# A change to a kernel

A Trainium2 kernel in raw Bass. Each change is traced through the code before it is run; then its result is given, and at the end why.

## The inputs

From the reference program:

~~~python
kernel_name = 'mk_early_fusion_d1_tok_img512_r4_da2f59'
~~~

The reference program's inputs, by name, type and shape:

~~~text
x: float32 [128, 3, 196, 196]
txt: float32 [128, 128, 128]
L0_tok_W: float32 [128, 588]
L0_tok_b: float32 [128]
L0_tok_token: float32 [1, 128]
L0_tok_pos: float32 [197, 128]
L0_attn_Wk: float32 [128, 32]
L0_attn_bk: float32 [32]
L0_attn_Wq: float32 [128, 32]
L0_attn_bq: float32 [32]
L0_attn_Wv: float32 [128, 128]
L0_attn_bv: float32 [128]
L0_attn_set_weights: float32 [4]
L0_attn_pos_freqs: float32 [8]
L0_attn_Wg: float32 [128, 128]
L0_attn_bg: float32 [128]
L0_attn_pos_weight: float32 [1]
L0_attn_Wo: float32 [128, 128]
L0_attn_bo: float32 [128]
L0_ffn_gate_w: float32 [64, 128]
L0_ffn_w1: float32 [64, 128, 64]
L0_ffn_w3: float32 [64, 128, 64]
L0_ffn_w2: float32 [64, 64, 128]
L0_ffn_sw1: float32 [128, 128]
L0_ffn_sw3: float32 [128, 128]
L0_ffn_sw2: float32 [128, 128]
~~~

## The kernel

This version passes the check below. Parts that the changes do not touch are left out, as marked.

~~~python
from contextlib import ExitStack
import numpy as np
import concourse.bass as bass
from concourse import mybir
F32 = mybir.dt.float32
BF16 = mybir.dt.bfloat16
I32 = mybir.dt.int32
U32 = mybir.dt.uint32
ALU = mybir.AluOpType
ACT = mybir.ActivationFunctionType
AX = mybir.AxisListType
B, C, H, G = 128, 3, 196, 14
P = H // G
D = 128
NIMG = G * G + 1
NTXT = 128
L = NIMG + NTXT
# ... lines 18 to 20 left out
PAIRS = B // 2
TILE = 128
TILES = [(0, TILE), (TILE, NIMG - TILE), (NIMG, NTXT)]
NT = len(TILES)
T1 = TILES[1][1]
BELOW = [L - i * TILE for i in range(NT)]
BEGIN = [sum(BELOW[0:i]) for i in range(NT + 1)]
CP = C * P
XW = G * H
PATCHES = G * G
CHUNKS = [(0, 5), (5, 5), (10, 4)]
COPIES = 3
SHIFT = 5
KROWS = COPIES * CP
# ... lines 35 to 38 left out
SPARE = 4 * TILE
# ... lines 40 to 51 left out
for _n, _w in (("ident", 128), ("pos", L), ("tok", 2 * NT), ("sel", SETS), ("query", 1), ("key", 1), ("delta", 2), ("dpos", 1),
# ... lines 53 to 57 left out
def constants():
# ... lines 59 to 63 left out
    put("ident", np.eye(128))
# ... lines 65 to 68 left out
    q1 = np.arange(TILE, L)[None, :]
    m1 = p + TILE <= q1
    q2 = np.arange(2 * TILE, L)[None, :]
    m2 = (p + NIMG <= q2) & (p + NIMG >= 2 * TILE)
    mask = np.concatenate([m0, m1, m2], 1).astype(np.float32)
    n = np.concatenate([invn[:, i * TILE:L] for i in range(NT)], 1)
# ... lines 75 to 83 left out
    put("dump", TOKENS + p + TILE * np.arange(4)[None, :])
    put("empty", TOKENS + (8 * p + np.arange(8)[None, :]) % SPARE)
    return t
BEHIND = 2
class Pair:
    def __init__(self, c):
        self.c = c
    def back(self, n):
        return Pair(self.c - n)
    @property
    def u(self):
        return self.c % 2
    @property
    def x(self):
        return self.c % 4
    def runs(self, more=0):
        return 0 <= self.c < PAIRS + more
    def count(self):
        return self.c + 1
    def uses(self, of):
        return self.c // of + 1
LATER = tuple(range(8, PAIRS, 11))[0:5]
def later(pair):
# ... lines 107 to 112 stand in the diff
def wait(eng, sem, pair, back):
    q = pair.back(back)
    if q.runs():
        eng.wait_ge(sem, q.count())
def wait_dma(eng, sems, pair, each, back=0):
    q = pair.back(back)
    if q.runs():
        n = len(sems)
        eng.wait_ge(sems[q.c % n], q.uses(n) * (16 * each))
class Experts:
    def __init__(self, j, m):
        self.j, self.m = j, m
    def number(self):
        return self.j * 4 + self.m
    def next(self):
        return Experts(self.j, self.m + 1)
    @property
    def u(self):
        return self.m % 2
    @property
# ... lines 133 to 139 left out
def wait_expert(eng, sem, pair, back=0, each=1):
    n = pair.number() + (1 - back)
    if not pair.fixed() or n > 0:
        eng.wait_ge(sem, n * each)
def is_first(pair):
    return pair.fixed() and pair.number() == 0
def is_last(pair):
    return pair.fixed() and pair.number() == E // 2 - 1
def program(nc, t, out, slots_d):
    ctx = ExitStack()
    with ctx:
# ... lines 151 to 160 left out
        ident = cst("ident")
        w_tok = sb("w_tok", [KROWS, SHIFT, D])
# ... lines 163 to 165 left out
        pos_t = sb("pos_t", [D, NIMG])
# ... lines 167 to 177 left out
        sw1 = sb("sw1", [D, D])
        sw3 = sb("sw3", [D, D])
# ... lines 180 to 192 left out
        img = sb("img", [128, 2 * XW + XW + 2 * 2 * SHIFT * PATCHES])
        raw = img[0:2 * CP, 0:2 * XW].rearrange("p (u w) -> p u w", u=2)
        cols = img[0:2 * CP, 2 * XW:3 * XW].rearrange("p (b t) -> p b t", b=P)
        xk = img[0:KROWS, 3 * XW:].rearrange("p (u s m t) -> p u s m t", u=2, s=2, m=SHIFT)
        h_t = sb("h_t", [D, 2, 2 * TILE])
# ... lines 198 to 221 left out
        x2_t = sb("x2_t", [D, 2, L])
# ... lines 223 to 227 left out
        both = sb("both", [128, 2 * NT + 1, E], BF16)
# ... lines 229 to 244 left out
        sl = sb("sl", [D, 2, L])
        su = sb("su", [D, 2, L])
# ... lines 247 to 252 left out
        x2_l = sb("x2_l", [D, len(LATER), 2, L])
        rows_l = sb("rows_l", [128, len(LATER) - 1, 2 * NT, D])
        def rows_of(i):
            if i < len(LATER) - 1:
# ... lines 257 to 259 left out
        def columns_of(pair):
            return x2_l[:, LATER.index(pair.c)] if later(pair) else x2_t
# ... lines 262 to 273 left out
        xe_t = part(2, 4 * TILE)
# ... lines 275 to 287 left out
        emate = sb("emate", [128, 4])
        ekept = sb("ekept", [128, 4])
        edump = sb("edump", [128, 4])
        emove = sb("emove", [128, 4])
        etokf = sb("etokf", [128, 2, 4])
        etok = sb("etok", [128, 4, 4], I32)
        ye = part(4, 4, D)
        ysum = part(4, 4, D)
        mate = sb("mate", [128, 4, 4, CAP])
        bank = ctx.enter_context(nc.psum_tensor("bank", [128, 8, 512], F32))
        s_const, s_wload, s_init, s_small = sem("s_const"), sem("s_wload"), sem("s_init"), sem("s_small")
        s_zero = sem("s_zero")
        l_rows, l_f1, l_f3, l_sl = sem("l_rows"), sem("l_f1"), sem("l_f3"), sem("l_sl")
        l_su, l_o, l_fin, l_store = sem("l_su"), sem("l_o"), sem("l_fin"), sem("l_store")
        s_late, s_wtok = sem("s_late"), sem("s_wtok")
        s_pre_v, s_pre_a, s_pre_p, s_pre_pe = sem("s_pre_v"), sem("s_pre_a"), sem("s_pre_p"), sem("s_pre_pe")
        s_setup, s_mask, s_wraw = sem("s_setup"), sem("s_mask"), sem("s_wraw")
        s_xin, s_txt, s_store = sems("s_xin"), sems("s_txt"), sems("s_store")
        s_scat = [sem(f"s_scat{x}") for x in range(4)]
        s_spread = [sems(f"s_spread{n}") for n in range(COPIES)]
# ... lines 308 to 314 stand in the diff
        enames = """e_tr e_xt e_z e_silu e_g e_y0 e_sel e_wd e_wm e_w e_cur e_ya e_yb e_comb e_sum
            e_rows e_prep e_psum e_same e_pm e_place e_mate e_mt e_kept e_move e_tok""".split()
        X = {n: sem(n) for n in enames}
        e_load = [sem(f"e_load{i}") for i in range(4)]
        e_add = sems("e_add")
        block = ctx.enter_context(nc.Block())
        N_W = 5
        N_SMALL = 4
        N_LATE = 4 + 2 + 6 + 3
        def first_columns(eng, n):
            b0, count = CHUNKS[n]
            return eng.tensor_copy(cols[:, b0:b0 + count, :], raw[:, 0, :].rearrange("p (t b) -> p b t", b=P)[:, b0:b0 + count, :])
        colr = lambda n: t[n].rearrange("(h o) -> h o", o=1)
        row = lambda n, w: t[n].rearrange("(o h) -> o h", o=1).to_broadcast([128, w])
        @block.sync
        def _(sp):
            def empty_slots(n):
                pieces = SLOTS // 1024
                if n == 0:
                    sp.wait_ge(s_pre_p, 3)
# ... lines 335 to 350 left out
            def text(q):
                wait(sp, S["v_hb"], q, 2)
                txt = t["txt"][2 * q.c:2 * q.c + 2]
                sp.dma_start(h[:, q.u, :, 2, :], txt.rearrange("s p d -> p s d")).then_inc(s_txt[q.u], 16)
            def spread(q, n):
                b0, nb = CHUNKS[n]
                for i in range(2):
                    sp.dma_start(xk[n * CP:(n + 1) * CP, q.u, i, 0:nb, :], cols[i * CP:(i + 1) * CP, b0:b0 + nb, :])\
# ... lines 359 to 368 left out
            def store(q):
                sp.wait_ge(S["v_fin"], q.count())
# ... lines 371 to 374 left out
            def load_later():
                sp.wait_ge(s_init, 16 * (SLOTS // 1024 + 1))
                for i, c in enumerate(LATER):
# ... lines 378 to 380 left out
                    for x, (t0, _) in enumerate(TILES):
                        sp.dma_start(f[:, x], o[t0:t0 + TILE]).then_inc(l_rows, 16)
            def body(k):
                n3 = k.back(-3)
                n2 = k.back(-2)
                n1 = k.back(-1)
                p3 = k.back(3)
                if n1.runs():
                    if not first(n1):
# ... lines 390 to 398 left out
                if n2.runs():
                    if not first(n2):
                        spread_2(n2)
                    if not first(n2):
                        spread_1(n2)
                    if not first(n2):
# ... lines 405 to 411 left out
            sp.dma_start(pos_raw[:, 0, :], t["L0_tok_pos"][0:TILE, :]).then_inc(s_wload, 16)
            sp.dma_start(pos_raw[0:T1, 1, :], t["L0_tok_pos"][TILE:NIMG, :]).then_inc(s_wload, 16)
# ... lines 414 to 453 left out
        def _(pool):
# ... lines 455 to 462 left out
            pool.wait_ge(s_const, 16)
            g.tensor_copy(init_rows[:, :, T_COL], cst("empty")).then_inc(s_pre_p, 1)
            pool.wait_ge(s_pre_p, 3)
            def rstd(q):
                pool.wait_ge(S["v_ve"], q.count())
                half = 0 if q.runs() else 2 * NT
                g.tensor_tensor(out=rs[:, q.u, half:], in0=ve[:, q.u, half:], in1=neg_half[:, half:], op=ALU.pow).then_inc(S["p_rs"], 1)
            def ready(q):
                if first(q):
                    pool.wait_ge(s_init, 16 * (SLOTS // 1024 + 1))
                pool.wait_ge(S["v_slot"], q.count())
            def scatter(q, part):
                i = part % NT
                nt = TILES[i][1]
                for r in range(TOPK):
                    g.indirect_dma_start(
                        out=slots_d, out_offset=bass.IndirectOffsetOnAxis(
                            ap=slot[0:nt, q.x, r, part:part + 1], axis=0),
                        in_=xs[0:nt, q.x, part, :], in_offset=None, bounds_check=SLOTS - 1,
# ... lines 482 to 487 stand in the diff
                    scatter(p8, 0)
                    scatter(p8, 1)
                    scatter(p8, 2)
                if p4.runs(BEHIND):
                    rstd(p4)
# ... lines 493 to 498 stand in the diff
                pool.wait_ge(s_store[u], 16 * NT * (PAIRS // 2))
            pool.wait_ge(l_store, 16 * NT * len(LATER))
            last_row = pool.to_reg(TOKENS + SPARE - 1)
            def add(q):
                for e, ready in enumerate(("e_ya", "e_yb")):
                    wait_expert(pool, X[ready], q)
                    wait_expert(pool, e_add[e], q, 1, 32)
                    for m in (2 * e, 2 * e + 1):
                        g.indirect_dma_start(
                            out=out, out_offset=bass.IndirectOffsetOnAxis(ap=etok[:, q.load, m:m + 1], axis=0),
                            in_=ysum[:, q.load, m, :], in_offset=None, bounds_check=last_row,
                            compute_op=ALU.add).then_inc(e_add[e], 16)
            expert_pairs(pool, add)
            for e in range(2):
                pool.wait_ge(e_add[e], (E // 2) * 32)
        @block.scalar
        def _(act):
            a = nc.scalar
            def turn_columns(q, n):
# ... lines 518 to 537 left out
            def late_loads():
# ... lines 539 to 543 left out
                for name, dst in (("L0_attn_Wv", wv), ("L0_attn_Wg", wg), ("L0_attn_Wo", wo), ("L0_ffn_sw1", sw1),
                                  ("L0_ffn_sw3", sw3), ("L0_ffn_sw2", sw2)):
# ... lines 546 to 554 left out
            for i in range(2):
                act.dma_start(xk[CP:2 * CP, 0, i, 0:count, :], cols[i * CP:(i + 1) * CP, b0:b0 + count, :]).then_inc(s_spread[1][0], 16)
# ... lines 557 to 567 left out
            def normal_2(z):
                act.wait_ge(S["v_nb"], z.back(-BEHIND).count())
                wait_dma(act, s_scat, z, 4 * NT, 4)
                m = z.back(-BEHIND)
# ... lines 572 to 587 left out
            def shared_silu(z):
                act.wait_ge(S["pe_f1a"], z.count())
                if later(z):
                    a.activation(sl[:, 0, 0:TILE], bank[:, 0, 0:TILE], ACT.Silu).then_inc(S["a_sl"], 1)
                else:
                    a.activation(sl[:, :, :], bank[:, 0:2, 0:L], ACT.Silu).then_inc(S["a_sl"], 1)
            def columns_1(k):
                act.wait_ge(S["pe_tx"], k.count())
                if first(k):
# ... lines 597 to 602 left out
            def angles(k):
                act.wait_ge(S["pe_k"], k.count())
                a.activation(ph_t[:, :], bank[:, 3, 0:L], ACT.Tanh, bias=bkq[:, :]).then_inc(S["a_th"], 1)
            def distance(k):
                act.wait_ge(S["a_th"], k.count())
# ... lines 608 to 621 left out
            def gate(k):
                act.wait_ge(S["pe_g"], k.count())
                wait(act, S["v_u"], k, 1)
                a.activation(gt[:, :, :], bank[:, 4:6, 0:L], ACT.Tanh, bias=bg_half[:, :], scale=0.5)\
                    .then_inc(S["a_g"], 1)
# ... lines 627 to 630 left out
            def body(k):
                n1 = k.back(-1)
                p1 = k.back(1)
                p2 = k.back(2)
                p3 = k.back(3)
                p4 = k.back(4)
# ... lines 637 to 641 left out
                if p2.runs():
                    weighted_halves(p2)
# ... lines 644 to 673 left out
            def store_later(i):
                act.wait_ge(l_fin, i + 1)
                c = LATER[i]
# ... lines 677 to 680 left out
            for i in range(len(LATER)):
                act.wait_ge(l_f1, i + 1)
                if i == 0:
                    act.wait_ge(S["v_fin"], PAIRS)
                else:
                    act.wait_ge(l_su, i)
                a.activation(sl[:, :, :], bank[:, 1:3, 0:L], ACT.Silu).then_inc(l_sl, 1)
                if i > 1:
                    store_later(i - 2)
            for i in range(len(LATER) - 2, len(LATER)):
# ... lines 691 to 700 left out
        def _(pe):
            mm = nc.tensor.matmul
            tr = nc.tensor.transpose
            pe.wait_ge(s_const, 16)
            pe.wait_ge(s_pre_v, 1)
            for m in range(SHIFT):
                ins = tr(bank[0:KROWS, (4, 6)[m // 4], (m % 4) * D:(m % 4 + 1) * D], w_pad[:, m, :], ident)
            ins.then_inc(s_pre_pe, 1)
            pe.wait_ge(s_wload, 16 * N_W)
            tr(bank[:, 0, 0:TILE], pos_raw[:, 0, :], ident)
            tr(bank[:, 0, TILE:NIMG], pos_raw[0:T1, 1, :], ident[0:T1, 0:T1])
            tr(bank[:, 1, 0:E], gate_raw[:, :], ident[0:E, 0:E]).then_inc(s_pre_pe, 1)
            def position_products():
                pe.wait_ge(s_pre_a, 3)
                mm(bank[:, 2, 0:L], feat[:, 0:TILE], feat[:, :], start=True, stop=True)
                mm(bank[:, 7, 0:L - TILE], feat[:, TILE:2 * TILE], feat[:, TILE:L], start=True, stop=False,
                   skip_group_check=True)
                mm(bank[:, 7, BELOW[1]:BELOW[1] + BELOW[2]], feat[:, NIMG:L], feat[:, 2 * TILE:L], start=False, stop=True,
                   skip_group_check=True).then_inc(s_pre_pe, 1)
            def token(k):
# ... lines 721 to 732 stand in the diff
                pe.wait_ge(S["v_v"], y.count())
                for s in range(2):
                    ins = mm(bank[:, 4 + s, 0:L], wg[:, :], x_t[:, s, :], start=True, stop=True)
                ins.then_inc(S["pe_g"], 1)
            def token_rows(k):
                pe.wait_ge(S["v_ht"], k.count())
                for s in range(2):
                    for i in range(2):
# ... lines 741 to 750 stand in the diff
                ins.then_inc(S["pe_o"], 1)
            def scores(y):
                pe.wait_ge(S["a_qs"], y.count())
                pe.wait_ge(S["v_w"], y.count())
                wait(pe, S["a_sl"], y, 2)
                for i, (t0, _) in enumerate(TILES):
                    for s in range(2):
                        r = slice(64 * s, 64 * s + 64)
                        b = (6, 1)[s]
                        at = 0 if i < 2 else BELOW[1]
                        dst = bank[:, b + (i > 0), at:at + BELOW[i]]
                        ins = mm(dst, kq[r, y.u, 0, t0:t0 + TILE], kq[r, y.u, 1, i * TILE:L], start=(i < 2), stop=(i != 1),
                                 skip_group_check=True)
                ins.then_inc(S["pe_sc"], 1)
            def counts(w):
                pe.wait_ge(S["v_bp"], w.count())
                flat = both[:, :, :].rearrange("p t e -> p (t e)")
                n = 2 * NT + 1
                mm(bank[:, 0, 0:n * E], below[:, :], flat, start=True, stop=False)
                halves = bank[:, 0, 0:2 * NT * E].rearrange("p (j i e) -> p j i e", i=2, e=E)
                mm(halves[:, :, 1, :], ones[:, :], both[:, 0:2 * NT, :].rearrange("p (j i) e -> p j i e", i=2)[:, :, 0, :],
                   start=False, stop=False)
                for j in range(NT):
                    c = 2 * j + 2
                    ins = mm(bank[:, 0, c * E:n * E], ones[:, :], two[:, j:j + 1, :].to_broadcast([128, n - c, E]),
                             start=False, stop=(j == NT - 1))
                ins.then_inc(S["pe_pf"], 1)
            def position_out(y, s):
                for i in range(NT):
                    ins = mm(bank[:, 6 + s, i * TILE:L], v[:, y.u, s, i, :], pos_a[:, BEGIN[i]:BEGIN[i + 1]],
                             start=(i == 0), stop=(i == NT - 1))
                ins.then_inc(S[f"pe_pa{s}"], 1)
            def position_out_0(y):
                wait(pe, S["a_lg"], y, 2)
                position_out(y, 0)
            def position_out_1(y):
                position_out(y, 1)
            def phase_out(y, s):
                flat = a_t[:, s].rearrange("p a l -> p (a l)")
                for i in range(NT):
                    ins = mm(bank[:, 6 + s, i * TILE:L], v[:, y.u, s, i, :], flat[:, BEGIN[i]:BEGIN[i + 1]],
                             start=(i == 0), stop=(i == NT - 1))
                ins.then_inc(S[f"pe_ta{s}"], 1)
            def phase_out_0(y):
                pe.wait_ge(S["v_ma"], y.count())
                phase_out(y, 0)
            def phase_out_1(y):
                phase_out(y, 1)
            def transpose_2(z):
                pe.wait_ge(S["a_x2"], z.count())
                wait(pe, S["a_xt"], z, -2)
                for s in range(2):
                    for i, (t0, nt) in enumerate(TILES):
# ... lines 804 to 832 stand in the diff
                if first(k):
                    pe.wait_ge(s_setup, 1)
                for s in range(2):
                    for i, (t0, nt) in enumerate(TILES):
                        ins = tr(bank[:, 1 + s, t0:t0 + nt], xh[0:nt, s * NT + i, :], ident[0:nt, 0:nt])
                ins.then_inc(S["pe_tx"], 1)
            def logit_rows(z):
                pe.wait_ge(S["a_lgt"], z.count())
                for i, (t0, _) in enumerate(TILES):
                    ins = tr(bank[:, 6, i * TILE:(i + 1) * TILE], lg_t[:, t0:t0 + TILE], ident)
                ins.then_inc(S["pe_lg"], 1)
            def project(y):
                pe.wait_ge(S["v_tot"], y.count())
                for s in range(2):
                    for i, (t0, _) in enumerate(TILES):
                        ins = mm(bank[:, s, i * D:(i + 1) * D], tot[:, s, t0:t0 + TILE], wo[:, :], start=True, stop=True)
                ins.then_inc(S["pe_wo"], 1)
            def values(k):
                pe.wait_ge(S["a_xt"], k.count())
                wait(pe, S["v_fin"], k, 3)
                for s in range(2):
                    for i, (t0, _) in enumerate(TILES):
                        ins = mm(bank[:, 4 + s, i * D:(i + 1) * D], x_t[:, s, t0:t0 + TILE], wv[:, :], start=True, stop=True)
                ins.then_inc(S["pe_v"], 1)
            def angles(k):
                wait(pe, S["a_h"], k, -1)
                for s in range(2):
                    ins = mm(bank[64 * s:64 * s + 64, 3, 0:L], wkq[:, :], x_t[:, s, :], start=True, stop=True)
                ins.then_inc(S["pe_k"], 1)
            def body(k):
                p1 = k.back(1)
                p2 = k.back(2)
                p3 = k.back(3)
                p4 = k.back(4)
                if p3.runs():
                    project(p3)
                if p4.runs():
                    logit_rows(p4)
# ... lines 871 to 888 stand in the diff
                    counts(p4)
                    shared_out(p4)
                if k.runs():
                    token_rows(k)
                if p1.runs():
                    transpose_1(p1)
                if p2.runs():
                    phase_out_0(p2)
                    phase_out_1(p2)
                if p3.runs():
                    transpose_2(p3)
                if p1.runs():
                    values(p1)
                    angles(p1)
                if p3.runs():
                    logits(p3)
            steps(body, 0, 4)
            def later_hidden(i):
                if i == 0:
                    pe.wait_ge(S["a_lgt"], PAIRS)
                    pe.wait_ge(S["v_fin"], PAIRS)
                else:
                    pe.wait_ge(l_sl, i)
                for s in range(2):
                    ins = mm(bank[:, 1 + s, 0:L], sw1[:, :], x2_l[:, i, s, :], start=True, stop=True)
# ... lines 914 to 916 left out
                for s in range(2):
                    ins = mm(bank[:, 3 + s, 0:L], sw3[:, :], x2_l[:, i, s, :], start=True, stop=True)
                ins.then_inc(l_f3, 1)
            def later_out(i):
# ... lines 921 to 925 left out
                for s in range(2):
                    for x, (t0, _) in enumerate(TILES):
                        ins = mm(bank[:, 6 + s, x * D:(x + 1) * D], su[:, s, t0:t0 + TILE], sw2[:, :], start=True, stop=True)
                ins.then_inc(l_o, 1)
            later_hidden(0)
            for i in range(1, len(LATER)):
                later_hidden(i)
                later_out(i - 1)
            later_out(len(LATER) - 1)
            pe.wait_ge(l_fin, len(LATER))
            def turn(q):
                pe.wait_ge(e_load[q.load], (q.j + (q.m // 4 + 1)) * 64)
                wait_expert(pe, X["e_xt"], q, 2)
                for i in range(4):
                    ins = tr(bank[:, q.u, i * TILE:(i + 1) * TILE], rows[:, q.load, i, 0:D], ident)
                ins.then_inc(X["e_tr"], 1)
            def hidden(q):
                wait_expert(pe, X["e_xt"], q)
                wait_expert(pe, X["e_g"], q, 2)
                for i in range(2):
                    for e in range(2):
                        ins = mm(bank[64 * e:64 * e + 64, 2 + q.u, i * CAP:(i + 1) * CAP],
# ... lines 948 to 950 left out
            def result(q):
# ... lines 952 to 955 left out
                for i in range(2):
                    for e in range(2):
                        r = slice(64 * e, 64 * e + 64)
                        ins = mm(bank[:, 4 + 2 * e + q.u, i * D:(i + 1) * D], ge[r, q.u, i * TILE:(i + 1) * TILE],
                                 w2[r, q.load, :], start=True, stop=True)
                ins.then_inc(X["e_y0"], 1)
            def combine(q, back):
                u, b = (q.m - back) % 2, (q.m - back) % 4
                wait_expert(pe, X["e_mt"], q, back)
                wait_expert(pe, X["e_tok"], q, back)
                wait_expert(pe, X["e_yb"], q, back + 2)
                wait_expert(pe, X["e_ya"], q, back + 1)
                last = is_last(q) and back == 0
                for e, to in ((0, 6 + u), (1, 4 + (1 - u)))[0:1 if last else 2]:
                    for i in range(2):
                        for m in (2 * e, 2 * e + 1):
                            ins = mm(bank[:, to, CAP + i * D:CAP + (i + 1) * D], mate[:, b, m, i * TILE:(i + 1) * TILE],
# ... lines 973 to 989 left out
        def _(dve):
            vv = nc.vector
            TS, TT, STT = vv.tensor_scalar, vv.tensor_tensor, vv.scalar_tensor_tensor
# ... lines 993 to 998 left out
            vv.memset(h_t[:, :, NIMG:2 * TILE], 0.0)
# ... lines 1000 to 1020 left out
            for m in range(SHIFT):
                ins = vv.tensor_copy(w_tok[:, m, :], bank[0:KROWS, (4, 6)[m // 4], (m % 4) * D:(m % 4 + 1) * D])
            ins.then_inc(s_wtok, 1)
            dve.wait_ge(s_pre_pe, 2)
            TS(pos_t[:, 1:NIMG], bank[:, 0, 1:NIMG], b_col[:, :], None, ALU.add)
            for s in range(2):
                TS(h_t[:, s, 0:1], bank[:, 0, 0:1], tok_col[:, :], None, ALU.add)
# ... lines 1028 to 1032 left out
            link(TS(ph[:, 0, :], l_row, freq[:, :], TWO_PI, ALU.mult, ALU.mult))
            link(TS(ph[:, 1, :], ph[:, 0, :], float(1 / (2 * np.pi)), None, ALU.mult))
            link(TS(ph[:, 2, :], ph[:, 1, :], ROUND, None, ALU.add))
            link(TS(ph[:, 1, :], ph[:, 2, :], -ROUND, None, ALU.add))
            link(STT(ph[:, 2, :], ph[:, 1, :], -TP1, ph[:, 0, :], ALU.mult, ALU.add))
            link(STT(ph[:, 3, :], ph[:, 1, :], -TP2, ph[:, 2, :], ALU.mult, ALU.add))
            link(STT(ph[:, 2, :], ph[:, 1, :], -TP3, ph[:, 3, :], ALU.mult, ALU.add))
            link(TS(ph[:, 0, :], ph[:, 2, :], cst("dpos", 40), None, ALU.subtract))
            link(STT(ph[:, 3, :], ph[:, 0, :], -1.0, ph[:, 0, :], ALU.mult, ALU.max))
            link(TS(ph[:, 2, :], ph[:, 3, :], -1.0, float(np.pi / 2), ALU.mult, ALU.add))
# ... lines 1043 to 1045 left out
            link(TS(setx[:, 2 * SETS:3 * SETS], setx[:, SETS:2 * SETS], wcol[:, 3:4], None, ALU.mult))
            link(TT(setx[:, 3 * SETS:4 * SETS], setx[:, 2 * SETS:3 * SETS], cst("sel"), ALU.mult))
# ... lines 1048 to 1050 left out
            def finish_setup():
# ... lines 1052 to 1054 left out
                TS(bg_half[:, :], bg_col[:, :], 0.5, None, ALU.mult)
                dve.wait_ge(s_pre_pe, 3)
                link(STT(pos_a[:, 0:L], bank[:, 2, 0:L], wcol[:, 6:7], cst("maskn")[:, 0:L], ALU.mult, ALU.mult))
                link(STT(pos_a[:, L:], bank[:, 7, 0:BELOW[1] + BELOW[2]], wcol[:, 6:7], cst("maskn")[:, L:], ALU.mult, ALU.mult))
                vv.memset(wcol[:, 7:8], 0.0).then_inc(s_setup, 1)
            def moments(q):
                wait(dve, S["v_st1"], q, 0)
                wait(dve, S["v_st2"], q, 2)
                TT(ms[:, q.u], st[:, q.u, :, 1], st[:, q.u, :, 4], ALU.add)
                TT(dm[:, :], st[:, q.u, :, 1], st[:, q.u, :, 4], ALU.subtract)
                TT(m2[:, :], st[:, q.u, :, 2], st[:, q.u, :, 5], ALU.add).then_inc(S["v_mm"], 1)
            def square(q):
                dve.wait_ge(S["v_mm"], q.count())
                TT(dd[:, :], dm[:, :], dm[:, :], ALU.mult).then_inc(S["v_dd"], 1)
            def total(q):
                dve.wait_ge(S["v_dd"], q.count())
                STT(vs[:, :], dd[:, :], D / 4.0, m2[:, :], ALU.mult, ALU.add).then_inc(S["v_vs"], 1)
            def scaled(q):
                dve.wait_ge(S["v_vs"], q.count())
                TS(ve[:, q.u], vs[:, :], 1.0 / D, LN_EPS, ALU.mult, ALU.add).then_inc(S["v_ve"], 1)
            def bias_scale(q):
                dve.wait_ge(S["p_rs"], q.count())
                half = 0 if q.runs() else 2 * NT
# ... lines 1078 to 1084 stand in the diff
                    finish_setup()
            def indices(w):
                dve.wait_ge(S["v_imax"], w.count())
                TT(xs[:, w.x, :, E_COL:E_COL + 2], topi[:, :, 0:2],
                   cst("absent").rearrange("p (t o) -> p t o", o=1).to_broadcast([128, 2 * NT, 2]), ALU.add).then_inc(S["v_idx"], 1)
            def one_hot(w):
                dve.wait_ge(S["v_idx"], w.count())
                for r in range(2):
                    ins = TT(hot[:, r, :, :], cst("iota")[:, 0:E].rearrange("p (o e) -> p o e", o=1).to_broadcast([128, 2 * NT, E]),
                             xs[:, w.x, :, E_COL + r:E_COL + r + 1].to_broadcast([128, 2 * NT, E]), ALU.is_equal)
                ins.then_inc(S["v_hot"], 1)
            def either(w):
                dve.wait_ge(S["v_hot"], w.count())
                TT(both[:, 0:2 * NT, :], hot[:, 0, :, :], hot[:, 1, :, :], ALU.add).then_inc(S["v_both"], 1)
            def block_pairs(w):
                dve.wait_ge(S["v_both"], w.count())
                pairs = both[:, 0:2 * NT, :].rearrange("p (j i) e -> p j i e", i=2)
                TT(two[:, :, :], pairs[:, :, 0, :], pairs[:, :, 1, :], ALU.add).then_inc(S["v_bp"], 1)
            def image_stats(k):
                dve.wait_ge(S["a_h"], k.count())
# ... lines 1105 to 1107 left out
            def add_shared(w):
                dve.wait_ge(S["pe_o"], w.count())
                wait_dma(dve, s_store, w, NT, 2)
                if later(w):
                    vv.tensor_copy(fin[:, w.u], h2[:, w.u]).then_inc(S["v_fin"], 1)
                    return
                TT(fin[:, w.u].rearrange("p (s t) d -> p s (t d)", s=2), bank[:, 4:6, 0:NT * D],
                   h2[:, w.u].rearrange("p (s t) d -> p s (t d)", s=2), ALU.add).then_inc(S["v_fin"], 1)
            def mask(y, s, done, b):
                TT(a_t[:, s, 0, :], bank[:, b, 0:L], cst("maskn")[:, 0:L], ALU.mult)
                n = BELOW[1] + BELOW[2]
                TT(a_t[:, s, 1, 0:n], bank[:, b + 1, 0:n], cst("maskn")[:, L:], ALU.mult).then_inc(S[done], 1)
# ... lines 1120 to 1124 left out
            def running(w):
                dve.wait_ge(S["pe_pf"], w.count())
                prev, now = carry[:, 1 - w.u, :], carry[:, w.u, :]
                TT(cnt[:, :, :], bank[:, 0, 0:2 * NT * E].rearrange("p (t e) -> p t e", e=E),
                   prev.rearrange("p (o e) -> p o e", o=1).to_broadcast([128, 2 * NT, E]), ALU.add)
                TT(now, bank[:, 0, 2 * NT * E:(2 * NT + 1) * E], prev, ALU.add).then_inc(S["v_cnt"], 1)
            def pick(w):
                dve.wait_ge(S["v_cnt"], w.count())
                for r in range(2):
                    ins = TT(picked[:, r, :, :], hot[:, r, :, :], cnt[:, :, :], ALU.mult)
# ... lines 1135 to 1139 left out
            def over_full(w):
# ... lines 1141 to 1143 left out
                TS(over[:, :, :], place, CAP - 0.5, FAR, ALU.is_gt, ALU.mult)
                STT(slotf[:, :, :], expert, float(CAP), place, ALU.mult, ALU.add).then_inc(S["v_over"], 1)
            def slots(w):
                dve.wait_ge(S["v_over"], w.count())
                TT(slot[:, w.x, :, :], slotf[:, :, :], over[:, :, :], ALU.add).then_inc(S["v_slot"], 1)
            def text_stats(q):
                wait_dma(dve, s_txt, q, 1)
                for i in (2, NT + 2):
                    ins = vv.bn_stats(st[:, q.u, i, :], h[:, q.u, i // NT, i % NT, :])
            def weigh_position(y):
                dve.wait_ge(S["a_g"], y.count())
                dve.wait_ge(S["pe_pa0"], y.count())
                STT(gpos[:, :, :], gt[:, :, :], -1.0, bank[:, 6:8, 0:L], ALU.add, ALU.mult).then_inc(S["v_w"], 1)
            def weigh_sets(y):
                dve.wait_ge(S["pe_ta1"], y.count())
                STT(gsets[:, :, :], gt[:, :, :], 1.0, bank[:, 6:8, 0:L], ALU.add, ALU.mult).then_inc(S["v_u"], 1)
            def mix(y):
                dve.wait_ge(S["v_u"], y.count())
                TT(tot[:, :, :], gsets[:, :, :], gpos[:, :, :], ALU.subtract).then_inc(S["v_tot"], 1)
            def residual(k):
                TT(hbo[:, k.u], h[:, k.u].rearrange("p s t d -> p (s t) d"), xh[:, :, :], ALU.add).then_inc(S["v_hb"], 1)
            def residual_bias(k):
                TT(hbo[:, k.u], hbo[:, k.u], bo_row[:, :].rearrange("p (o d) -> p o d", o=1).to_broadcast([128, 2 * NT, D]),
                   ALU.add)
            def shared_product(z):
# ... lines 1169 to 1175 stand in the diff
                for i in range(2 * NT):
                    ins = vv.max(top[:, i, :], lg[:, i, :])
                ins.then_inc(S["v_max"], 1)
            def second_rows(y):
                dve.wait_ge(S["pe_wo"], y.count())
                TT(h2[:, y.u].rearrange("p (s t) d -> p s (t d)", s=2), bank[:, 0:2, 0:NT * D],
                   hbo[:, y.u].rearrange("p (s t) d -> p s (t d)", s=2), ALU.add).then_inc(S["v_h2"], 1)
            def low_high(z):
                dve.wait_ge(S["v_max"], z.count())
                TS(lo[:, :, :], top[:, :, 0:2], -1.0, None, ALU.min)
                TS(hi[:, :, :], top[:, :, 0:2], -1.0, None, ALU.max).then_inc(S["v_lohi"], 1)
            def second_stats(y):
                dve.wait_ge(S["v_h2"], y.count())
                for i in range(2 * NT):
                    ins = vv.bn_stats(st[:, y.back(-BEHIND).u, 2 * NT + i, :], h2[:, y.u, i, :])
                ins.then_inc(S["v_st2"], 1)
            def top_indices(z):
                for i in range(2 * NT):
                    ins = vv.max_index(topi[:, i, :], top[:, i, :], lg[:, i, :])
                ins.then_inc(S["v_imax"], 1)
# ... lines 1196 to 1198 left out
            def score_low(z):
                dve.wait_ge(S["a_small"], z.count())
                STT(sgl[:, :, :], rlo[:, :, :], 0.5 / SIG_M1, slo[:, :, :], ALU.mult, ALU.mult)
            def score(z):
                STT(sg[:, :, :], thi[:, :, :], 1.0, sgl[:, :, :], ALU.add, ALU.mult).then_inc(S["v_sg"], 1)
            def score_sum(z):
                dve.wait_ge(S["v_sg"], z.count())
                STT(ssum[:, :], sg[:, :, 0], 1e-20, sg[:, :, 1], ALU.add, ALU.add)
            def score_inverse(z):
                vv.reciprocal(sinv[:, :], ssum[:, :]).then_inc(S["v_sinv"], 1)
            def gate_weights(z):
                dve.wait_ge(S["v_sinv"], z.count())
                for r in range(2):
                    ins = STT(xs[:, z.x, :, W_COL + r], sg[:, :, r], ROUTE, sinv[:, :], ALU.mult, ALU.mult)
            def value_rows(k):
                dve.wait_ge(S["pe_v"], k.count())
                TT(v[:, k.u], bank[:, 4:6, 0:NT * D].rearrange("p s (t d) -> p s t d", d=D),
                   bv_row[:, :].rearrange("p (a b d) -> p a b d", a=1, b=1).to_broadcast([128, 2, NT, D]), ALU.add)\
                    .then_inc(S["v_v"], 1)
            def body(k):
                p1 = k.back(1)
                p2 = k.back(2)
                p3 = k.back(3)
                p4 = k.back(4)
                if p2.runs():
                    value_rows(p2)
                    residual(p2)
                if p1.runs():
                    image_stats(p1)
                if p3.runs():
                    second_rows(p3)
                if p4.runs():
                    top_values(p4)
                if p3.runs():
                    second_stats(p3)
                if p1.runs(BEHIND):
                    moments(p1)
                if p4.runs():
                    low_high(p4)
                if p1.runs(BEHIND):
                    square(p1)
                    total(p1)
                    scaled(p1)
                if p4.runs():
# ... lines 1243 to 1250 stand in the diff
                if p1.runs(BEHIND):
                    bias_scale(p1)
                if k.runs():
# ... lines 1254 to 1264 stand in the diff
                    mask_0(p2)
                if p4.runs():
                    running(p4)
                    score_sum(p4)
                    pick(p4)
                    add_shared(p4)
                    places(p4)
                    score_inverse(p4)
                    over_full(p4)
                    gate_weights(p4)
                    slots(p4)
                if p2.runs():
                    weigh_sets(p2)
                    mix(p2)
            steps(body, 0, 4)
            def later_product(i):
                dve.wait_ge(l_f3, i + 1)
                dve.wait_ge(l_sl, i + 1)
                if i == 0:
                    dve.wait_ge(S["pe_o"], PAIRS)
                else:
                    dve.wait_ge(l_o, i)
                TT(su[:, :, :], sl[:, :, :], bank[:, 3:5, 0:L], ALU.mult).then_inc(l_su, 1)
            def later_sum(i):
                dve.wait_ge(l_o, i + 1)
                r = rows_of(i).rearrange("p (s t) d -> p s (t d)", s=2)
                TT(r, bank[:, 6:8, 0:NT * D], r, ALU.add).then_inc(l_fin, 1)
            later_product(0)
            dve.wait_ge(l_rows, 16 * NT * len(LATER))
            for i in range(1, len(LATER)):
                later_product(i)
                later_sum(i - 1)
            later_sum(len(LATER) - 1)
            def prepare(q):
# ... lines 1299 to 1303 left out
                TT(esum[:, :], col(E_COL), col(E_COL + 1), ALU.add).then_inc(X["e_sum"], 1)
                TT(ewd[:, :], col(W_COL), col(W_COL + 1), ALU.subtract).then_inc(X["e_wd"], 1)
                TT(epd[:, :], col(P_COL + 1), col(P_COL), ALU.subtract)
                wait_expert(dve, X["e_cur"], q)
                TT(esel[:, :], col(E_COL), ecur[:, u, :], ALU.is_equal).then_inc(X["e_sel"], 1)
                wait_expert(dve, X["e_sum"], q)
                STT(edif[:, :], ecur[:, u, :], -2.0, esum[:, :], ALU.mult, ALU.add).then_inc(X["e_psum"], 1)
                wait_expert(dve, X["e_wd"], q)
                wait_expert(dve, X["e_sel"], q)
                TT(epm[:, :], esel[:, :], epd[:, :], ALU.mult).then_inc(X["e_pm"], 1)
                TT(ewm[:, :], esel[:, :], ewd[:, :], ALU.mult).then_inc(X["e_wm"], 1)
                wait_expert(dve, X["e_psum"], q)
                TS(esame[:, :], edif[:, :], 1.0, -1000.0, ALU.is_equal, ALU.mult).then_inc(X["e_same"], 1)
                wait_expert(dve, X["e_pm"], q)
                TT(eplace[:, :], epm[:, :], col(P_COL), ALU.add).then_inc(X["e_place"], 1)
                wait_expert(dve, X["e_wm"], q)
                TT(ew[:, u, :], ewm[:, :], col(W_COL + 1), ALU.add).then_inc(X["e_w"], 1)
                TT(edump[:, :], cst("dump")[:, 0:4], col(T_COL), ALU.subtract)
# ... lines 1322 to 1331 left out
                TT(emove[:, :], ekept[:, :], edump[:, :], ALU.mult).then_inc(X["e_move"], 1)
                wait_expert(dve, X["e_move"], q)
                TT(etokf[:, u, :], emove[:, :], col(T_COL), ALU.add).then_inc(X["e_prep"], 1)
            def gated(q):
                wait_expert(dve, X["e_silu"], q)
                wait_expert(dve, X["e_y0"], q, 2)
                TT(ge[:, q.u, :], ae[:, q.u, :], bank[:, 2 + q.u, CAP:2 * CAP], ALU.mult).then_inc(X["e_g"], 1)
            def weighted(q):
# ... lines 1340 to 1343 left out
                for i in range(4):
                    TS(ye[:, q.load, i, :], bank[:, 4 + 2 * (i // 2) + q.u, (i % 2) * D:(i % 2 + 1) * D],
                       ew[:, q.u, i:i + 1], None, ALU.mult)
                wait_expert(dve, X["e_prep"], q)
                vv.tensor_copy(etok[:, q.load, :], etokf[:, q.u, :]).then_inc(X["e_tok"], 1)
            def finish_even(q):
# ... lines 1350 to 1354 left out
                TT(ysum[:, q.load, 0:2, :], bank[:, 4 + q.u, CAP:CAP + 2 * D].rearrange("p (i d) -> p i d", d=D),
                   ye[:, q.load, 0:2, :], ALU.add).then_inc(X["e_ya"], 1)
            def finish_odd(q, back):
                u, b = (q.m - back) % 2, (q.m - back) % 4
                wait_expert(dve, X["e_comb"], q, back)
                TT(ysum[:, b, 2:4, :], bank[:, 6 + u, CAP:CAP + 2 * D].rearrange("p (i d) -> p i d", d=D),
# ... lines 1361 to 1397 left out
~~~

## The check

Each version is built for the chip and then run in the instruction-level simulator with its race detector on. The run must end, and the outputs must be finite and agree with the reference within bounds. A version can fail by a data race, a semaphore race, a deadlock, NaN or inf, wrong values, a read of memory that it has not written, or a refusal by the build. The simulator fills memory that was never written with NaN and refuses most reads of bytes that still belong to an earlier tile. The race detector takes semaphore waits and drains, with what follows from them, as order. Queue order serves between TensorE's matmuls and transposes, except in the row-tile case below; on another engine it does not order a compute instruction's write after an earlier compute instruction's read, whatever the distance. It also counts as data races, when nothing orders them, two engines on one PSUM bank and 32-partition quadrant, reads included; two matmuls from different row tiles of one tiling mode into one bank and quadrant; and two Pool instructions in which different Q7 cores both read or both write the same 16 partitions, the cores being counted from each operand's start partition. A wait on an engine's compute instruction covers its earlier compute instructions. Most reads of SBUF or PSUM bytes last written under another tensor's name are refused, padding included.

## Change 1, to the kernel above

~~~diff
--- before.py
+++ after.py
@@ -107,6 +107,8 @@
     return pair.c in LATER
 def first(pair):
     return pair.c == 0
+def products(pair):
+    return pair.count() - sum(c <= pair.c for c in LATER)
 def steps(body, begin, end):
     for k in range(begin, PAIRS + end):
         body(Pair(k))
@@ -308,7 +310,7 @@
         names = """pe_tok pe_th pe_tx pe_k pe_v pe_g pe_sc pe_pf pe_pa0 pe_pa1 pe_ta0 pe_ta1 pe_tx2 pe_f1a  pe_lgt  pe_f3b pe_lg pe_wo pe_o
             v_ht  v_st1 v_mm v_dd v_vs v_ve v_nb v_v v_ma v_mb v_w v_u v_tot v_hb  v_h2 v_st2
              v_max v_lohi v_imax v_idx v_hot v_both v_bp v_cnt v_pick v_place v_over v_slot v_fin
-              v_sg  v_sinv
+              v_sg  v_sinv v_su
             a_d0 a_d1 a_d2 a_h a_xh a_xt a_th a_abs a_sin a_qs a_g a_x2 a_x2t a_lgt a_sl a_lg a_small
             p_rs""".split()
         S = {n: sem(n) for n in names}
@@ -482,6 +484,7 @@
                         oob_is_err=False).then_inc(s_scat[q.x], 16)
             def body(k):
                 p4 = k.back(4)
+                p5 = k.back(5)
                 p8 = k.back(8)
                 if p8.runs():
                     ready(p8)
@@ -493,6 +496,9 @@
                 if p8.runs():
                     scatter(p8, 3)
                     scatter(p8, 4)
+                if p5.runs():
+                    pool.wait_ge(S["pe_wo"], p5.count())
+                if p8.runs():
                     scatter(p8, 5)
             steps(body, 4, 8)
             for u in range(2):
@@ -721,12 +727,12 @@
                 wait_dma(pe, s_spread[0], k, 2)
                 wait_dma(pe, s_spread[1], k, 2)
                 wait_dma(pe, s_spread[2], k, 2)
-                wait(pe, S["a_g"], k, 2)
+                wait(pe, S["a_th"], k, 2)
                 if first(k):
                     pe.wait_ge(s_wtok, 1)
                 for m in range(SHIFT):
                     r = slice(0, KROWS if m + (COPIES - 1) * SHIFT < P else KROWS - CP)
-                    ins = mm(bank[:, 5, 0:2 * PATCHES], w_tok[r, m, :], xk[r, k.u, :, m, :],
+                    ins = mm(bank[:, 3, 0:2 * PATCHES], w_tok[r, m, :], xk[r, k.u, :, m, :],
                              start=(m == 0), stop=(m == SHIFT - 1))
                 ins.then_inc(S["pe_tok"], 1)
             def gates(y):
@@ -741,10 +747,10 @@
                         ins = tr(bank[:, 3, (2 * s + i) * D:(2 * s + i + 1) * D], h_t[:, s, i * TILE:(i + 1) * TILE], ident)
                 ins.then_inc(S["pe_th"], 1)
             def shared_out(w):
-                wait(pe, S["v_ht"], w, -4)
                 if later(w):
                     tr(bank[:, 4, 0:TILE], ident, ident).then_inc(S["pe_o"], 1)
                     return
+                pe.wait_ge(S["v_su"], products(w))
                 for s in range(2):
                     for i, (t0, _) in enumerate(TILES):
                         ins = mm(bank[:, 4 + s, i * D:(i + 1) * D], su[:, s, t0:t0 + TILE], sw2[:, :], start=True, stop=True)
@@ -804,29 +810,31 @@
                         ins = tr(bank[:, 1 + s, t0:t0 + nt], xs[0:nt, z.x, s * NT + i, 0:D], ident[0:nt, 0:nt])
                 ins.then_inc(S["pe_tx2"], 1)
             def shared_3b(z):
-                wait(pe, S["v_fin"], z, 1)
-                wait(pe, S["a_g"], z, -2)
                 if later(z):
-                    tr(bank[:, 4, 0:TILE], ident, ident).then_inc(S["pe_f3b"], 1)
+                    wait(pe, S["v_fin"], z, 1)
+                    wait(pe, S["a_g"], z, -2)
+                    tr(bank[:, 5, 0:TILE], ident, ident).then_inc(S["pe_f3b"], 1)
                 else:
-                    mm(bank[:, 4, 0:L], sw3[:, :], x2_t[:, 1, :], start=True, stop=True).then_inc(S["pe_f3b"], 1)
+                    mm(bank[:, 5, 0:L], sw3[:, :], x2_t[:, 1, :], start=True, stop=True).then_inc(S["pe_f3b"], 1)
             def shared_1a(z):
-                if later(z):
-                    tr(bank[:, 0, 0:TILE], ident, ident).then_inc(S["pe_f1a"], 1)
-                else:
-                    mm(bank[:, 0, 0:L], sw1[:, :], x2_t[:, 0, :], start=True, stop=True).then_inc(S["pe_f1a"], 1)
+                wait(pe, S["v_h2"], z, -1)
+                if not later(z):
+                    mm(bank[:, 0, 0:L], sw1[:, :], x2_t[:, 0, :], start=True, stop=True)
             def logits(z):
                 pe.wait_ge(S["a_x2t"], z.count())
                 for s in range(2):
                     ins = mm(bank[E * s:E * s + E, 2, 0:L], gate_t[:, :], columns_of(z)[:, s, :], start=True, stop=True)
                 ins.then_inc(S["pe_lgt"], 1)
             def shared_1b(z):
-                wait(pe, S["v_h2"], z, -1)
-                if not later(z):
-                    mm(bank[:, 1, 0:L], sw1[:, :], x2_t[:, 1, :], start=True, stop=True)
+                if later(z):
+                    tr(bank[:, 0, 0:TILE], ident, ident).then_inc(S["pe_f1a"], 1)
+                else:
+                    mm(bank[:, 1, 0:L], sw1[:, :], x2_t[:, 1, :], start=True, stop=True).then_inc(S["pe_f1a"], 1)
             def shared_3a(z):
                 if not later(z):
-                    mm(bank[:, 3, 0:L], sw3[:, :], x2_t[:, 0, :], start=True, stop=True)
+                    wait(pe, S["v_fin"], z, 1)
+                    wait(pe, S["a_g"], z, -2)
+                    mm(bank[:, 4, 0:L], sw3[:, :], x2_t[:, 0, :], start=True, stop=True)
             def transpose_1(k):
                 pe.wait_ge(S["a_xh"], k.count())
                 wait(pe, S["v_mb"], k, 1)
@@ -871,18 +879,18 @@
                 if p2.runs():
                     gates(p2)
                     position_out_1(p2)
+                if k.runs():
+                    token(k)
+                    if first(k):
+                        position_products()
                 if p4.runs():
+                    shared_1a(p4)
                     shared_1b(p4)
                 if p2.runs():
                     position_out_0(p2)
                 if p4.runs():
                     shared_3a(p4)
                     shared_3b(p4)
-                    shared_1a(p4)
-                if k.runs():
-                    token(k)
-                    if first(k):
-                        position_products()
                 if p2.runs():
                     scores(p2)
                 if p4.runs():
@@ -1078,7 +1086,7 @@
                 STT(nb[:, q.u, half:], ms[:, q.u, half:], -0.5, rs[:, q.u, half:], ALU.mult, ALU.mult).then_inc(S["v_nb"], 1)
             def token_sum(k):
                 dve.wait_ge(S["pe_tok"], k.count())
-                TT(h_t[:, :, 1:NIMG], bank[:, 5, 0:2 * PATCHES].rearrange("p (s t) -> p s t", s=2),
+                TT(h_t[:, :, 1:NIMG], bank[:, 3, 0:2 * PATCHES].rearrange("p (s t) -> p s t", s=2),
                    pos_t[:, 1:NIMG].rearrange("p (o t) -> p o t", o=1).to_broadcast([D, 2, PATCHES]), ALU.add)\
                     .then_inc(S["v_ht"], 1)
                 if first(k):
@@ -1169,7 +1177,7 @@
                 dve.wait_ge(S["pe_f3b"], z.count())
                 dve.wait_ge(S["a_sl"], z.count())
                 if not later(z):
-                    TT(su[:, :, :], sl[:, :, :], bank[:, 3:5, 0:L], ALU.mult)
+                    TT(su[:, :, :], sl[:, :, :], bank[:, 4:6, 0:L], ALU.mult).then_inc(S["v_su"], 1)
             def top_values(z):
                 dve.wait_ge(S["a_lg"], z.count())
                 TS(xs[:, z.x, :, T_COL], xs[:, z.x, :, T_COL], 8.0 * L, None, ALU.add)
@@ -1243,8 +1251,6 @@
                     top_indices(p4)
                     score_reciprocal(p4)
                     indices(p4)
-                if p2.runs():
-                    weigh_position(p2)
                 if p4.runs():
                     one_hot(p4)
                     score_low(p4)
@@ -1254,11 +1260,15 @@
                     text_stats(k)
                 if p4.runs():
                     either(p4)
-                    shared_product(p4)
+                if k.runs():
+                    token_sum(k)
+                if p4.runs():
                     block_pairs(p4)
                     score(p4)
-                if k.runs():
-                    token_sum(k)
+                if p2.runs():
+                    weigh_position(p2)
+                if p4.runs():
+                    shared_product(p4)
                 if p2.runs():
                     residual_bias(p2)
                     mask_1(p2)
~~~

### Trace

1. The diff, hunk by hunk.
 - `products(pair)`: new count of non-later pairs.
 - `names`: new semaphore `v_su`.
 - Pool `body`: `p5`, and a wait on `pe_wo` for p5 ahead of `scatter(p8, 5)`.
 - `token`: bank 5 becomes bank 3; its wait becomes `a_th` of k-2.
 - `shared_out`: loses the `v_ht` wait, gains `v_su >= products(w)`.
 - `shared_3b`: bank 5; its waits stay only for later pairs. `shared_1a` gets the `v_h2` wait of z+1 and loses its increment; `shared_1b` gets `pe_f1a` and loses the wait. `shared_3a` uses bank 4 and has the `v_fin`/`a_g` waits.
 - PE `body`: token and shared_1a move forward; shared_3a/3b now follow shared_1a.
 - `token_sum` reads bank 3; `shared_product` reads banks 4:6 and increments `v_su`.
 - DVE `body`: token_sum moves before block_pairs; weigh_position and shared_product move after score.

2. `products` and `v_su`. PAIRS is 64 and LATER is 8, 19, 30, 41, 52. For w=7 `count()` is 8, minus 0, so 8 increments are needed from pairs 0 to 7. For w=9 it is 10-1=9. For w=63 it is 64-5=59, and 59 products increment. Later pairs return before the wait. One engine increments it, so the count closes.

3. Pool wait. At Pool step k, `pe_wo` of k-5 comes from PE step k-2 (`project(p3)`). Does it make a cycle? `normal_2(z)` waits for the scatter of z-4, which now needs `pe_wo` of z-1. PE issues `project(z-1)` at step z+2, and `transpose_2(z)` only at step z+3. The project needs `v_tot` of z-1 from DVE step z+1, which is older still. `rstd(p4)` stands before the new wait in its step. No printed cycle.

4. Bank 3. PE order in a step: `token(k)`, `token_rows(k)`, `angles(p1)`, all in bank 3. Token at k follows the angles of k-2 issued at step k-1; its reader is the Tanh that increments `a_th`, and `wait(pe, S["a_th"], k, 2)` covers it. `token_rows` waits `v_ht` of k, which covers `token_sum`. `angles(p1)` waits `a_h` of k. At k=64 there is no token and no `a_h` wait, but `scores(62)` waits `a_qs`; the printed chain `distance` waits `a_th` stands behind that, though the `a_qs` producer is left out. `first` order is otherwise kept: `finish_setup` waits `s_pre_pe` 3, and position_products still follows token directly.

5. Banks 4 and 5, middle trip k=20. `gates(18)` waits `v_v` of 18. `shared_3a(16)` waits `v_fin` of 15 and `a_g` of 18, so the gate's read of banks 4:6 is finished. `shared_product(16)` waits `pe_f3b`, which covers 3a as an earlier PE instruction. `shared_out(16)` waits `v_su`, so the product's read and `su` are finished. `values(19)` waits `v_fin` of 16. For a later z, 3a is skipped and 3b has the waits itself. At the tail, k=67, `a_g` of 65 is skipped, but no gate is open then; `v_fin` of 62 is still waited. This closes.

6. `sl` and `su`. Could Silu of z overwrite `sl` before the product of z-1 has read it? `pe_f1a` of z follows `shared_out(z-1)` on PE, which waits `v_su`, or for a later z-1 there is no product. This closes, at the tail too.

7. Bank 0. Its PE users in a step are `project(p3)`, `shared_1a(p4)` (for a later pair `shared_1b(p4)` instead) and `counts(p4)`. The reader of counts is DVE: `TT(cnt..., bank[:, 0, 0:2 * NT * E]...)` in `running`, ending in `v_cnt`. What orders the next PE write after that read? At a middle trip, k=20: `project(17)` waits `v_tot` of 17. DVE issued `mix(17)` at step 19 after `running(15)`, so the wait covers it. Then `shared_1a(16)` waits `v_h2` of 17, which covers `second_rows(17)`. Closed for the middle.

8. Bank 0 on the last trip, k=67. p3 is pair 64, so `project` does not run. p4 is pair 63. `shared_1a(63)` starts with `wait(pe, S["v_h2"], z, -1)`: the pair is 64, `runs()` is false, and no wait is emitted. It then writes `bank[:, 0, 0:L]`. The last PE user of bank 0 was `counts(62)` at step 66, read by `running(62)`. In the passing code, shared_1a came after shared_3b, whose `wait(pe, S["v_fin"], z, 1)` gave `v_fin` of 62; `add_shared(62)` follows `running(62)` on DVE. Now that wait sits in `shared_3a`, which PE issues after shared_1a.

9. Does another wait before that write cover `running(62)`? PE waits since `counts(62)`:
 - `shared_out(62)` waits `v_su` for pair 62. DVE step 66 issues shared_product before `running(p4)`, so that wait does not cover the later read.
 - `transpose_2(63)` waits `a_x2` of 63. `normal_2(63)` waits `v_nb` count 66, from `bias_scale(65)` at DVE step 66, also before running.
 - `logits(63)` waits `a_x2t`, and `logit_rows(63)` waits `a_lgt`: both ACT results.
 - token, gates, values, angles and scores do not run at these trips: p1 and p2 are at least 64.
 ACT lines in between are left out, but every printed link leads to DVE work ahead of `running(62)`. No printed wait reaches `v_cnt` of 62 or anything after it.

10. Consequence. PE may write bank 0 over all partitions while VectorE reads it. The Trainium skill's PSUM page says a TensorE write and a VectorE read on one bank and quadrant collide, and that software must guard by bank and quadrant. The bytes overlap as well, so a late read would also see wrong counts.

11. A second place: counts against Silu. `counts(w)` waits only `v_bp`. Formerly shared_product, which waits `a_sl`, preceded block_pairs, so `v_bp` implied that the Silu read of `bank[:, 0:2, 0:L]` was finished. Now block_pairs precedes it. In the middle `scores(p2)` waits `a_sl` of p4 just before. At k=66 and 67 scores does not run, so `counts(62)` and `counts(63)` may write bank 0 while ACT reads it. The remaining link is `score_low`, which waits `a_small`; whether Silu precedes that ACT instruction is left out. This one is possible, not settled.

12. Weighing. `v_su`, bank 3, banks 4/5 and the Pool wait hold. The unguarded `shared_1a(63)` write to bank 0 against `running(62)` rests on printed lines; the counts/Silu pair at k=66 would be met earlier but depends on hidden ACT order. Both are of one kind: PSUM accesses by two engines with nothing between them. No deadlock or build refusal was found. The forecast is a data race in the pipeline's drain.

Verdict before the run: it fails with a data race (chance of passing: 8 in 100).

### Result

The version failed with a data race.

~~~text
PsumBankConflict: PSUM bank conflict (core 0): PE WRITE(bank) and the earlier Activation READ(bank) both use PSUM bank 0, partitions 0-31, and nothing orders them: the earlier instruction is Activation instruction #2124 and engine PE is only synchronized with Activation instructions through #2123.
Prior Instruction I-7858 : ACT Activation wait:S[pe_f1a]>=63 out=[dt.float32@sl_set:[[650, 128], [1, 650]]] in=[dt.float32@bank_set:[[4096, 128], [512, 2], [1, 325]], 0, 1, 0] func=ActivationFunctionType.Silu  update:S[a_sl]++1
Current Instruction I-14483 :  PE Matmult wait:S[v_bp]>=63 out=[dt.float32@bank_set:[[4096, 128], [1, 448]]] in=[dt.bfloat16@both_set:[[448, 128], [1, 448]], dt.bfloat16@below_set:[[128, 128], [1, 128]]] start_tensor_calc=True stop_tensor_calc=False tile_size=(128, 128) tile_position=(0, 0) 
~~~

## Trying a fix

Step 11: the Silu waiting `pe_f1a` 63 and the matmul waiting `v_bp` 63 are pair 62 at trip 66. PE is synchronized only through Activation #2123; Silu is #2124. `counts` needs `a_sl` itself; step 8's `shared_1a(63)` likewise needs `v_cnt` of 62.

~~~diff
--- before.py
+++ after.py
@@ -771,4 +771,5 @@
             def counts(w):
                 pe.wait_ge(S["v_bp"], w.count())
+                pe.wait_ge(S["a_sl"], w.count())
                 flat = both[:, :, :].rearrange("p t e -> p (t e)")
                 n = 2 * NT + 1
@@ -819,4 +820,5 @@
             def shared_1a(z):
                 wait(pe, S["v_h2"], z, -1)
+                wait(pe, S["v_cnt"], z, 1)
                 if not later(z):
                     mm(bank[:, 0, 0:L], sw1[:, :], x2_t[:, 0, :], start=True, stop=True)
~~~

`a_sl` rises once per pair, later pairs included, so its wait orders `counts` after that Silu. `scores` already waits the same count in middle trips, so no new cycle is expected. `v_cnt` of the previous pair comes from the previous DVE trip and closes bank 0 for `shared_1a(63)`; elsewhere `v_h2` of the next pair implies it. The remaining risk is another dropped order in the drain, resting on left-out ACT lines. Chance of passing: 86 in 100.

The patched version passed the check.

The run confirms that both waits together pass the check; neither was tested alone, and the patched version was not run on a chip. The `a_sl` wait cures the reported fault: it adds order only at trips 66 and 67, since `scores` supplies it before. The `v_cnt` wait adds order at most for z=63. Given up are the overlap of `counts` with Silu in the drain and that of `shared_1a(63)` with `running(62)`. The forecast's remaining risk rested on left-out ACT lines.

## Why change 1 failed

Two engines that use one PSUM bank and quadrant need order between them, reads included. The rule is in the check's text and in the Trainium skill's PSUM page. Before the change, `shared_product(p4)`, which waits `a_sl`, stood ahead of `block_pairs(p4)` on DVE, so `v_bp` implied that Silu had finished.

A chip can be harmed: the page says such overlap raises `PSUM_COLLISION` with wrong reads, and a late Silu would read counts instead of hidden values. Whether the timing overlaps on a chip is not run.

The trace in hindsight. Step 11 holds the reported pair with the right cause. It left this "possible, not settled", since the order of Silu and the `a_small` instruction is left out; the message settles that nothing covers the Silu. Step 12 put `shared_1a(63)` against `running(62)` in front, while saying rightly that the counts pair would be met earlier. No run shows that second race: the failing run stopped before it, and the patched version carries a wait for it. It rests on steps 8 and 9, whose printed links hold on a recount; the ACT lines left out between them could still order the two, so this race is inferred.

To carry over. When a change reorders instructions whose semaphore waits another engine relied on transitively, list what each moved wait covered and recheck it on the drain trips, where substitute waits in skipped stages (here `scores`) vanish.
